# A change to a kernel

A Trainium2 kernel in raw Bass. Each change is traced through the code before it is run; then its result is given, and at the end why.

## The inputs

From the reference program:

~~~python
kernel_name = 'mk_seq_preln_d1_jaxref_r4_4ca510'
~~~

The reference program's inputs, by name, type and shape:

~~~text
L0_attn_hidden_states: float32 [2, 2048, 256]
L0_attn_w_qkv: float32 [768, 256]
L0_attn_b_qkv: float32 [768]
L0_ffn_ln1_w: float32 [256]
L0_ffn_ln1_b: float32 [256]
L0_ffn_ln2_w: float32 [256]
L0_ffn_ln2_b: float32 [256]
L0_ffn_conv_w: float32 [256, 1, 3]
L0_ffn_attn_w: float32 [256, 768]
L0_ffn_proj_w: float32 [256, 256]
L0_ffn_router_w: float32 [256, 4]
L0_ffn_expert_wv: float32 [4, 256, 2048]
L0_ffn_expert_proj: float32 [4, 1024, 256]
~~~

## The kernel

This version passes the check below. Parts that the changes do not touch are left out, as marked.

~~~python
import concourse.bass as bass
from concourse import mybir
from contextlib import ExitStack
FP32 = mybir.dt.float32
BF16 = mybir.dt.bfloat16
FP32R = mybir.dt.float32r
ALU = mybir.AluOpType
ACT = mybir.ActivationFunctionType
AX = mybir.AxisListType
B = 2
T = 2048
C = 256
P = 128
NT = T // P
CH = C // P
H = 16
D = C // H
HG = 4
NG = H // HG
QC = 512
NC = T // QC
TC = QC // P
VW = D + 1
NP = 12
HD = 32
ONES2 = 1.0019378662109375
E4 = 4
F = 4 * C
NE = B * NT + E4 - 1
# ... lines 30 to 33 left out
R_MAX = 3 * D
N = B * NT
class Phase:
    def __init__(self, nc, ctx, tag):
# ... lines 38 to 43 stand in the diff
    def __init__(self, nc, ctx):
        ph = Phase(nc, ctx, "N")
        self.st = ph.sb("st", [P, N, 6], FP32)
        self.mv = ph.sb("mv", [P, N, 2], FP32)
        self.ve = ph.sb("ve", [P, 2, N], FP32)
        self.sd = ph.sb("sd", [P, 2, N], FP32)
        self.rs = ph.sb("rs", [P, 2, N], FP32)
        self.nb = ph.sb("nb", [P, N], FP32)
        self.IDF = ph.sb("IDF", [P, P], FP32)
        self.summed = ph.sem("summed")
        self.var_ready = ph.sem("var_ready")
        self.sd_ready = ph.sem("sd_ready")
        self.loaded = ph.sem("loaded")
        self.x_stored = ph.sem("x_stored")
        self.stk_loaded = [ph.sem(f"stk_loaded{i}") for i in range(2)]
    def add_rows(self, dve, X, n):
        return dve.bn_stats(self.st[:, n, :], X[:, n, :])
    def sum_up(self, dve, b, last):
# ... lines 62 to 68 left out
        dve.tensor_scalar(self.ve[:, 0, t], self.mv[:, t, 1], EPS, None, ALU.add).then_inc(self.var_ready, 1)
        dve.tensor_scalar(self.ve[:, 1, t], self.mv[:, t, 1], 1.0 + EPS, EPS * EPS, ALU.mult, ALU.add).then_inc(self.var_ready, 1)
# ... lines 71 to 74 left out
    def invert(self, dve, b):
        t = slice(NT * b, NT * (b + 1))
        dve.wait_ge(self.sd_ready, b + 1)
        return dve.reciprocal(self.rs[:, :, t], self.sd[:, :, t])
class Projection:
    def __init__(self, nc, ctx):
        ph = Phase(nc, ctx, "PC")
        self.W = ph.ctx.enter_context(nc.sbuf_tensor("WPC", [P, CH, 3 * C], FP32, side="right"))
        self.RC = ph.ctx.enter_context(nc.sbuf_tensor("RCPC", [P, NT, 2, D], FP32, side="right"))
        self.RS = ph.ctx.enter_context(nc.sbuf_tensor("RSPC", [P, NT, 2, D], FP32, side="right"))
        self.LW = ph.ctx.enter_context(nc.sbuf_tensor("LWPC", [P, CH], FP32, side="right"))
        self.LB = ph.ctx.enter_context(nc.sbuf_tensor("LBPC", [P, CH], FP32, side="right"))
        self.CW = ph.ctx.enter_context(nc.sbuf_tensor("CWPC", [P, CH, 3], FP32, side="right"))
        self.N_CONST = 16 * 6
def local_phase(nc, PS, V, X, norm, later, src, w_dram, bias_c, bias_v, even_odd, identf, x_out):
    ctx = ExitStack()
    with ctx:
        ph = Phase(nc, ctx, "A")
        sb, sem = ph.sb, ph.sem
        G = N // TC
        R = 4
        NB = QC // HD
        W = sb("W", [P, CH, 3 * C], FP32)
        IDF = norm.IDF
        BC = sb("BC", [P, 2, CH], FP32)
        BV = sb("BV", [P, C], FP32)
        EO = sb("EO", [P, 2], FP32)
        BQ = sb("BQ", [P, CH], FP32)
        BK = sb("BK", [P, CH, 2], FP32)
        ZB = sb("ZB", [P, QC], BF16)
        st = sb("st", [P, N, 6], FP32)
        mv = sb("mv", [P, N, 2], FP32)
        ve = sb("ve", [P, N], FP32)
        sd = sb("sd", [P, N], FP32)
        rs = sb("rs", [P, N], FP32)
# ... lines 110 to 113 left out
        mx = sb("mx", [P, R * NB], FP32)
        sm = sb("sm", [P, R * NB, HD], FP32)
        pr = sb("pr", [P, 2, R, 2, 2 * CH, P // HD, HD], FP32)
        yT = sb("yT", [P, HG, D, P], FP32)
        rd = sb("rd", [P, 2, TC, HG], FP32)
        yo = sb("yo", [P, 4, HG, TC, D], FP32)
        pT = PS[:, 0, 0:C].rearrange("p (c t) -> p c t", c=CH)
        pQ = PS[:, 1, :]
        pV = PS[:, 2, 0:C]
        pO = PS[:, 3, :]
# ... lines 124 to 126 left out
        consts = sem("consts")
        rows = [sem(f"rows{k}") for k in range(G)]
        ones = sem("ones")
        dch = sem("dch")
# ... lines 131 to 133 left out
        hn_ready = sem("hn_ready")
# ... lines 135 to 140 left out
        s_done = sem("s_done")
# ... lines 142 to 144 left out
        pv_done = sem("pv_done")
        yt_ready = sem("yt_ready")
        y_done = sem("y_done")
        y_ready = sem("y_ready")
# ... lines 149 to 238 left out
            def link(ins):
                chain[0] += 1
                ins.then_inc(dch, 1)
                dve.wait_ge(dch, chain[0])
# ... lines 243 to 283 left out
            def results(u):
                dve.wait_ge(y_done, u + 1)
                o = pY[u % 2].rearrange("p (s j w) -> p s j w", s=TC, j=HG)
                link(dve.reciprocal(rd[:, u % 2, :, :], o[:, :, :, D]))
                if u >= 4:
                    dve.wait_ge(x_ready, u - 3)
                dve.tensor_tensor(yo[:, u % 4, :, :, :].rearrange("p j s d -> p s j d"), o[:, :, :, 0:D],
                                  rd[:, u % 2, :, :].unsqueeze(3).broadcast_to([P, TC, HG, D]), ALU.mult).then_inc(y_ready, 1)
# ... lines 292 to 328 left out
            def transposes(n):
                pe.wait_ge(hn_ready, n + 1)
                if n:
                    pe.wait_ge(ht_ready, n)
                if turned[0]:
                    pe.wait_ge(y_ready, turned[0])
                for c in range(CH):
                    last = pe.transpose(pT[:, c, :], hn[:, n % 4, c * P:(c + 1) * P], IDF[:, :])
                last.then_inc(tp_done, 1)
# ... lines 338 to 416 left out
def project_phase(nc, PS, V, X, norm, con, pt, stacks):
    ctx = ExitStack()
    with ctx:
        ph = Phase(nc, ctx, "PB")
        sb, sem = ph.sb, ph.sem
        W, RC, RS, LW, LB, CW = con.W, con.RC, con.RS, con.LW, con.LB, con.CW
        IDF, mv, rs = norm.IDF, norm.mv, norm.rs
# ... lines 424 to 430 left out
        pT = [PS[:, i, 0:CH * P].rearrange("p (c t) -> p c t", c=CH) for i in (0, 1)]
        pQ = [PS[:, i, :] for i in (2, 3)]
        pV = [PS[:, i, 0:C] for i in (4, 5)]
        pP = [PS[:, i, :].rearrange("p (n t) -> p n t", n=4) for i in (6, 7)]
        zeroed = sem("zeroed")
        dch = sem("dch")
        hn_ready = sem("hn_ready")
# ... lines 438 to 512 left out
            def link(ins):
                chain[0] += 1
                ins.then_inc(dch, 1)
                dve.wait_ge(dch, chain[0])
# ... lines 517 to 584 left out
        def _(pe):
            def transpose_rows(n):
                pe.wait_ge(hn_ready, n + 1)
# ... lines 588 to 592 left out
            def project(n):
                k, i = divmod(n, TC)
                pe.wait_ge(hc_ready, k + 1)
                if n >= 2:
                    pe.wait_ge(ro_ready, n - 1)
                    pe.wait_ge(v_ready, n - 1)
                def rows_of(c):
                    return hc[:, k % 2, c, i * P:(i + 1) * P]
                for c in range(CH):
                    pe.matmul(pQ[n % 2], rows_of(c), W[:, c, 0:2 * C], start=(c == 0), stop=(c == CH - 1))
                for c in range(CH):
                    last = pe.matmul(pV[n % 2], rows_of(c), W[:, c, 2 * C:3 * C], start=(c == 0), stop=(c == CH - 1))
                last.then_inc(qkv_done, 1)
# ... lines 606 to 612 left out
            pe.wait_ge(norm.loaded, con.N_CONST)
# ... lines 614 to 621 left out
def stack_loads(pt, stk, g, c):
    b, hg = divmod(g, NG)
    half, r0 = divmod(hg * HG * D, P)
    t = slice(c * QC, (c + 1) * QC)
    loads = []
    for n in range(len(PARTS_Q)):
        for a in range(2):
            part = (PARTS_Q, PARTS_K)[a][n]
            rows = pt[b, 4 * part + 2 * a + half, r0:r0 + HG * D, t].rearrange("(j x d) t -> x d j t", x=2, d=D)
            for x in range(2):
# ... lines 632 to 638 stand in the diff
        sb, sem = ph.sb, ph.sem
        GG = B * NG
        E = HG
        LEAD = 21
# ... lines 643 to 649 stand in the diff
            n = len(full) + TC
            return [diagonal.pop(0) if not full or i in places(n) else full.pop(0) for i in range(n)]
# ... lines 652 to 655 left out
        STEPS = [(c, kt, max(0, kt - TC * c) * P) for c in CHUNKS
                 for kt in spread(range(TC * c), range(TC * c, TC * (c + 1)), of_steps)]
        PAIRS = [(c, i, k, p) for c in CHUNKS
                 for i, k in spread([(i, k) for i in range(TC) for k in range(c)], [(i, c) for i in reversed(range(TC))], of_pairs)
                 for p in range(HG // 2)]
        NS = len(STEPS)
        assert len(PAIRS) == 2 * NS
        BEGIN = [min(s for s in range(NS) if STEPS[s][0] == c) for c in CHUNKS]
        LAST = [max(s for s in range(NS) if STEPS[s][0] == c) for c in CHUNKS]
        TAKEN = [max(n for n in range(2 * NS) if PAIRS[n][0] == c) // 2 - LEAD for c in CHUNKS]
        MROW = {t + 2: q for q, t in enumerate(TAKEN)}
        RESULT = {s + PVLAG + 2: q for q, s in enumerate(LAST)}
        def width(c, i, k):
            return min(QC, P * (TC * c + i + 1) - QC * k)
        def beside(s):
            items = []
            if 0 <= s + LEAD < NS * GG:
                g, r = divmod(s + LEAD, NS)
                items += [("scores", g, n) for n in (2 * r, 2 * r + 1)]
# ... lines 675 to 694 stand in the diff
        MK = sb("MK", [P, 2, P], FP32R)
# ... lines 696 to 705 stand in the diff
        consts = sem("consts")
        masks = sem("masks")
# ... lines 708 to 714 stand in the diff
        nm_ready = sem("nm_ready")
        nmr_ready = sem("nmr_ready")
        m_loaded = sem("m_loaded")
# ... lines 718 to 726 stand in the diff
        @block.sync
        def _(sp):
            def background(s):
                g, r = divmod(s, NS)
                if r < STACKS and g + 1 < GG:
                    if r == 0 and g + 1 >= NPAR:
                        sp.wait_ge(s_done, E * NS * (g + 2 - NPAR))
                    sp.wait_ge(s_done, max(1, E * s))
                    loads = [load for c in range(NC) for load in stack_loads(pt, stk[(g + 1) % NPAR], g + 1, c)]
                    for dst, rows in loads[r * N_LOAD // STACKS:(r + 1) * N_LOAD // STACKS]:
                        sp.dma_start(dst, rows).then_inc(stk_loaded[(g + 1) % NPAR], 16)
                elif later:
# ... lines 739 to 744 stand in the diff
                sp.wait_ge(nmr_ready, n + 1)
                if g >= NPAR:
                    sp.wait_ge(s_done, E * NS * (g - NPAR + 1))
                if n:
                    sp.wait_ge(m_loaded, 64 * n)
                for e in range(HG):
# ... lines 751 to 781 stand in the diff
                    r = R_BASE[x] + R_MAX
# ... lines 783 to 788 stand in the diff
            act.wait_ge(masks, 3)
            for s in range(NS * GG + PVLAG + 2):
                for e in range(E):
                    if s < NS * GG:
                        off = STEPS[s % NS][2]
                        n = E * s + e
                        act.wait_ge(s_done, n + 1)
                        if n >= NP:
                            act.wait_ge(pv_done, (n - NP) // E + 1)
                        act.activation(PR[:, n % NP, off:QC], pS[n % 3][:, off:QC], ACT.Exp).then_inc(e_done, 1)
                    if e == 0:
                        g, r = divmod(s - PVLAG - 1, NS)
                        if r in LAST and g >= 0:
# ... lines 802 to 816 stand in the diff
                dve.wait_ge(m_put, n + 1)
# ... lines 818 to 848 stand in the diff
                dve.tensor_copy(HV[:, :, :].rearrange("p x t -> p (x t)"), OT[:, 0, 0:2 * P]).then_inc(masks, 1)
                dve.tensor_copy(MQ[:, :, :].rearrange("p x t -> p (x t)"), OT[:, 1, 0:2 * P]).then_inc(masks, 1)
                dve.tensor_copy(MK[:, :, :].rearrange("p x t -> p (x t)"), OT[:, 1, 2 * P:4 * P]).then_inc(masks, 1)
            for kind, g, m in order:
                n = place[kind, g, m]
                if (kind, g, m) == first_masked:
                    put_masks()
                if kind == "scores":
# ... lines 857 to 874 stand in the diff
                w = width(c, i, k)
                out = pM[n % 2]
# ... lines 877 to 880 left out
                if k == c:
# ... lines 882 to 884 left out
                        pe.matmul(out[:, x, w - P:w], HV[r, 0, :], MQ[r, 0, :], start=False, stop=False)
                    for x in range(2):
# ... lines 887 to 910 stand in the diff
                if heads[0] == 0 and r in BEGIN:
                    pe.wait_ge(m_loaded, 64 * (NC * g + CHUNKS.index(c) + 1))
                diagonal = kt >= TC * c
                for e in heads:
# ... lines 915 to 917 left out
                    rows = rows_of(e % 2, R_MAX + 1)
                    last = pe.matmul(pS[n % 3][:, off:QC], stk[g % NPAR][rows, 1, e // 2, kt * P:(kt + 1) * P],
                                     stk[g % NPAR][rows, 0, e // 2, c * QC + off:(c + 1) * QC], start=True, stop=not diagonal)
                    if not diagonal:
                        last.then_inc(s_done, 1)
                if diagonal:
                    for e in heads:
                        rows = rows_of(e % 2, P // 2)
                        pe.matmul(pS[(E * s + e) % 3][:, off:off + P // 2], HV[rows, 0, :], MK[rows, 0, 0:P // 2], start=False, stop=False)
                    for e in heads:
                        rows = rows_of(e % 2, P // 2)
                        pe.matmul(pS[(E * s + e) % 3][:, off:off + P], HV[rows, 1, :], MK[rows, 1, :], start=False, stop=True).then_inc(s_done, 1)
            def weigh(s, half):
                g, r = divmod(s, NS)
                b, hg = divmod(g, NG)
                c, kt, off = STEPS[r]
# ... lines 934 to 940 stand in the diff
                    cols = slice(off, QC)
                    if half:
                        return
                for j in range(HG):
                    last = pe.matmul(pO[HD * j:HD * j + VW, cols], V[:, NT * b + kt, HG * hg + j, :],
                                     PR[:, (E * s + j) % NP, cols], start=r in BEGIN, stop=r in LAST and half == 1)
                if half or r in BEGIN:
                    last.then_inc(pv_done, 1)
            for s in range(FIRST, END):
                if s == 0:
                    pe.wait_ge(ones_put, 16 * 2 * NPAR)
                    pe.wait_ge(zeroed, 1)
                    pe.matmul(pO, ZB[:, 0:P], ZB[:, :], start=True, stop=True)
                items = beside(s)
# ... lines 955 to 967 left out
                if late and not begins:
                    weigh(s - PVLAG, 1)
                for t in items[2:]:
# ... lines 971 to 977 stand in the diff
        sb, sem = ph.sb, ph.sem
# ... lines 979 to 1008 stand in the diff
        var_ready = sem("var_ready")
        sd_ready = sem("sd_ready")
        hn_ready = sem("hn_ready")
        res_ready = sem("res_ready")
# ... lines 1013 to 1015 left out
        l_ready = sem("l_ready")
        stored = sem("stored")
# ... lines 1018 to 1033 stand in the diff
                sp.wait_ge(res_ready, TC * (k + 1))
                sp.dma_start(rows_out[:, t, :], HR[:, t, :]).then_inc(stored, 16)
# ... lines 1036 to 1051 stand in the diff
                    act.wait_ge(var_ready, k + 1)
# ... lines 1053 to 1064 stand in the diff
                    act.wait_ge(h_done, m + 1)
                    if m >= NR:
                        act.wait_ge(l_done, m - NR + 1)
                    for c in range(CH):
                        last = act.activation(hT[:, m % NR, c, :], pH[m % 2][:, c, :], ACT.Identity,
                                              scale=mem.LNW[:, c:c + 1], bias=mem.LNB[:, c:c + 1])
                    last.then_inc(hT_ready, 1)
        @block.vector
        def _(dve):
            chain = [0]
            def link(ins):
                chain[0] += 1
                ins.then_inc(dch, 1)
                dve.wait_ge(dch, chain[0])
            for s in range(N + TC + 1):
# ... lines 1080 to 1089 stand in the diff
                    for n in range(s - TC, s):
                        last = dve.bn_aggr(mv[:, n, :], st[:, n, :])
                    link(last)
                    dve.tensor_scalar(ve[:, t], mv[:, t, 1], EPS, None, ALU.add).then_inc(var_ready, 1)
                m = s - TC - 1
                if m >= 0 and m % TC == 0:
                    t = slice(m, m + TC)
# ... lines 1097 to 1122 stand in the diff
                if m >= 2:
                    pe.wait_ge(hT_ready, m - 1)
                for c in range(CH):
                    last = pe.transpose(pH[m % 2][:, c, :], H2[:, m, c * P:(c + 1) * P], mem.IDF[:, :])
                last.then_inc(h_done, 1)
            def route(m):
                pe.wait_ge(hT_ready, m + 1)
# ... lines 1130 to 1141 stand in the diff
                    route(n - BACK - LAG)
def expert_phase(nc, PS, mem, wp, rows, out):
    ctx = ExitStack()
    with ctx:
        ph = Phase(nc, ctx, "D")
        sb, sem = ph.sb, ph.sem
        LG, WL = mem.LG, mem.WV
# ... lines 1149 to 1164 left out
        base = sb("base", [P, E4], FP32)
# ... lines 1166 to 1168 left out
        place = sb("place", [P, N], FP32)
# ... lines 1170 to 1174 left out
        dst = sb("dst", [P, NE], mybir.dt.uint32)
# ... lines 1176 to 1186 left out
        yo = sb("yo", [P, 2, C], FP32)
# ... lines 1188 to 1198 left out
        dch = sem("dch")
# ... lines 1200 to 1222 left out
        o_stored = mem.o_stored
# ... lines 1224 to 1279 left out
            def link(ins):
                chain[0] += 1
                ins.then_inc(dch, 1)
                dve.wait_ge(dch, chain[0])
# ... lines 1284 to 1344 left out
            def y_out(j):
                dve.wait_ge(d_done, j + 1)
                if j >= 2:
                    dve.wait_ge(o_stored[j % 2], 16 * (j // 2))
                dve.tensor_tensor(yo[:, j % 2, :], pD, xs[:, j % NX, C:2 * C], ALU.add).then_inc(yo_ready, 1)
# ... lines 1350 to 1364 left out
        def _(pe):
            pe.wait_ge(mem.loaded, 16 * mem.n_loads)
            pe.wait_ge(oh_ready, 1)
            pe.matmul(pA, mem.LOWER[:, :], oh2, start=True, stop=True)
            pe.matmul(pB, mem.ONE[:, :], oh2, start=True, stop=True).then_inc(cnt_done, 1)
# ... lines 1370 to 1374 left out
            def rows_in(j):
                pe.wait_ge(xs_loaded[j % NX], 16 * (j // NX + 1))
                if j:
                    pe.wait_ge(xt_ready, j)
                for c in range(CH):
                    last = pe.transpose(pX[:, c, :], xs[:, j % NX, c * P:(c + 1) * P], mem.IDF[:, :])
                last.then_inc(x_tr, 1)
# ... lines 1382 to 1408 left out
            def down(j, e):
                pe.wait_ge(ut_ready, j + 1)
                if j == 0:
                    pe.wait_ge(wp_loaded, 16 * E4)
# ... lines 1413 to 1421 left out
            for j in range(NE):
                e = pe.value_load(eid[0:1, j:j + 1], min_val=0, max_val=E4 - 1)
                up(j, e)
                if j + 1 < NE:
                    rows_in(j + 1)
                if j:
                    down(j - 1, before)
                hidden(j)
# ... lines 1430 to 1475 stand in the diff
            later = [(con.W[:, :, :], wB), (con.RC[:, :, :, :], ropec), (con.RS[:, :, :, :], ropes),
                     (con.LW[:, :], ln1w), (con.LB[:, :], ln1b), (con.CW[:, :, :], cw)]
# ... lines 1478 to 1492 stand in the diff
    import concourse.bacc as bacc
    from concourse.bass_utils import run_bass_kernel_spmd as run
    def lay(name):
        return np.ascontiguousarray(inputs[name])
    def halves(w):
# ... lines 1498 to 1528 left out
    arrays.update({
# ... lines 1530 to 1536 left out
        "tiles": np.arange(NE, dtype=np.float32)[None],
        "one": np.ones((P, P), np.float32),
        "iota": np.ascontiguousarray(np.broadcast_to(np.arange(P, dtype=np.float32)[None], (P, P))),
        "row": np.arange(P, dtype=np.float32)[:, None].copy(),
    })
# ... lines 1542 to 1549 stand in the diff
    res = run(nc, [{k + "_dram": a for k, a in arrays.items()}], core_ids=[0])
    return res.results[0]["out_dram"].reshape(B, T, C)
~~~

## The check

Each version is built for the chip and then run in the instruction-level simulator with its race detector on. The run must end, and the outputs must be finite and agree with the reference within bounds. A version can fail by a data race, a semaphore race, a deadlock, NaN or inf, wrong values, a read of memory that it has not written, or a refusal by the build. The simulator fills memory that was never written with NaN and refuses most reads of bytes that still belong to an earlier tile.

## Change 1, to the kernel above

~~~diff
--- before.py
+++ after.py
@@ -38,6 +38,8 @@
         self.nc, self.ctx, self.tag = nc, ctx, tag
     def sb(self, name, shape, dt):
         return self.ctx.enter_context(self.nc.sbuf_tensor(name + self.tag, shape, dt))
+    def right(self, name, shape, dt):
+        return self.ctx.enter_context(self.nc.sbuf_tensor(name + self.tag, shape, dt, side="right"))
     def sem(self, name):
         return self.ctx.enter_context(self.nc.semaphore(name + self.tag))
 class Norm:
@@ -632,7 +634,46 @@
                 r = R_BASE[x] + n * D
                 loads.append((stk[:, :, :, :].bitcast(FP32)[r:r + D, a, :, t], rows[x]))
     return loads
-def attend_causal(nc, PS, V, norm, stk0, pt, mask_q, mask_k, identb, halves, y_out, early):
+class Results:
+    def __init__(self, nc, ctx, V, dram):
+        ph = Phase(nc, ctx, "Y")
+        self.N = B * NG * NC
+        self.CHUNKS = [2, 0, 3, 1]
+        self.dram = dram
+        self.OT = ph.right("OT", [P, 2, QC], FP32)
+        self.DEN = ph.right("DEN", [P, QC], FP32)
+        self.YT = [V[:, NT * b:NT * (b + 1), :, :].rearrange("p n h w -> p (n h w)")[:, 0:CH * T].rearrange("p (c t) -> p c t", c=CH)
+                   for b in range(B)]
+        self.ready = ph.sem("ready")
+        self.den_free = ph.sem("den_free")
+        self.den_put = ph.sem("den_put")
+        self.stored = [ph.sem(f"stored{i}") for i in range(2)]
+        self.loaded = [[ph.sem(f"loaded{b}{c}") for c in range(NC)] for b in range(B)]
+    def spread(self, sp, n):
+        sp.wait_ge(self.ready, n + 1)
+        sp.wait_ge(self.den_free, n + 1)
+        for j in range(HG):
+            sp.dma_start(self.DEN[HD * j:HD * j + D, :],
+                         self.OT[HD * j + D:HD * j + VW, n % 2, :].unsqueeze(1).broadcast_to([1, D, QC])).then_inc(self.den_put, 16)
+    def divide(self, pool, n):
+        pool.wait_ge(self.den_put, 64 * (n + 1))
+        pool.tensor_tensor(self.OT[:, n % 2, :], self.OT[:, n % 2, :], self.DEN[:, :], ALU.divide).then_inc(self.den_free, 1)
+    def store(self, sp, n):
+        g, q = divmod(n, NC)
+        b, hg = divmod(g, NG)
+        c = self.CHUNKS[q]
+        half, r0 = divmod(hg * HG * D, P)
+        sp.wait_ge(self.den_free, n + 2)
+        for j in range(HG):
+            sp.dma_start(self.dram[b, half, r0 + D * j:r0 + D * (j + 1), c * QC:(c + 1) * QC],
+                         self.OT[HD * j:HD * j + D, n % 2, :]).then_inc(self.stored[n % 2], 16)
+    def wait_stored(self, sp, n):
+        for i in range(2):
+            sp.wait_ge(self.stored[i], 64 * ((n - i + 1) // 2))
+    def load(self, sp, b, f, c):
+        t = slice(c * QC, (c + 1) * QC)
+        sp.dma_start(self.YT[b][:, f, t], self.dram[b, f, :, t]).then_inc(self.loaded[b][c], 16)
+def attend_causal(nc, PS, V, norm, mem, res, stk0, pt, mask_q, mask_k, identb, halves, early):
     ctx = ExitStack()
     with ctx:
         ph = Phase(nc, ctx, "TB")
@@ -643,7 +684,7 @@
         PVLAG = 2
         STACKS = 16
         NPAR = 2
-        NY = 4
+        PAST = 3
         CHUNKS = [2, 0, 3, 1]
         def spread(full, diagonal, places):
             full, diagonal = list(full), list(diagonal)
@@ -675,20 +716,21 @@
             for base in range(s // NS * NS - NS, s // NS * NS + 3 * NS, NS):
                 if 0 <= base < NS * GG and s - base in MROW:
                     items.append(("maxima", base // NS, MROW[s - base]))
-                if 0 <= base < NS * GG and s - base in RESULT:
-                    items.append(("results", base // NS, RESULT[s - base]))
             return items
+        def results_of(s):
+            return [(base // NS, RESULT[s - base]) for base in range(s // NS * NS - NS, s // NS * NS + NS, NS)
+                    if 0 <= base < NS * GG and s - base in RESULT]
         def masked(kind, g, m):
             return kind == "scores" and PAIRS[m][0] == PAIRS[m][2]
-        FIRST, END = -LEAD, NS * GG + PVLAG + 4
+        FIRST, END = -LEAD, NS * GG + PVLAG + 2
         order = [item for s in range(FIRST, END) for item in beside(s)]
         place = {item: n for n, item in enumerate(order)}
+        n_taken = [sum(kind == "scores" for kind, _, _ in order[:n]) for n in range(len(order) + 1)]
+        n_turned = [n - n_taken[n] for n in range(len(order) + 1)]
         stk = [stk0, sb("stk1", [P, 2, HG // 2, T], FP32R)]
         stk32 = [t[:, :, :, :].bitcast(FP32) for t in stk]
         PR = sb("PR", [P, NP, QC], FP32)
-        OT = sb("OT", [P, 2, QC], FP32)
-        YO = sb("YO", [P, NY, TC, HG * D], FP32)
-        IDF = norm.IDF
+        OT, DEN = res.OT, res.DEN
         IDB = sb("IDB", [P, P], BF16)
         HV = sb("HV", [P, 2, P], FP32R)
         MQ = sb("MQ", [P, 2, P], FP32R)
@@ -696,10 +738,8 @@
         ZB = sb("ZB", [P, QC], BF16)
         ON = sb("ON", [1, QC], FP32)
         mx = sb("mx", [P, 2, HG, TC, NC], FP32)
-        mm = sb("mm", [P, HG, TC], FP32)
         nmb = sb("nmb", [P, 2, HG * TC], BF16)
         nmr = sb("nmr", [HG * TC, 2, P], FP32)
-        rden = sb("rden", [P, TC, HG], FP32)
         pM = [PS[:, 2 * i:2 * i + 2, :] for i in range(2)]
         pS = [PS[:, i, :] for i in (4, 5, 6)]
         pO = PS[:, 7, :]
@@ -708,7 +748,6 @@
         zeroed = sem("zeroed")
         on_ready = sem("on_ready")
         ones_put = sem("ones_put")
-        dch = sem("dch")
         stk_loaded = norm.stk_loaded
         m_put = sem("m_put")
         m_got = sem("m_got")
@@ -718,9 +757,6 @@
         s_done = sem("s_done")
         e_done = sem("e_done")
         pv_done = sem("pv_done")
-        ot_ready = sem("ot_ready")
-        y_ready = sem("y_ready")
-        y_stored = [sem(f"y_stored{i}") for i in range(NY)]
         early_done = sem("early_done")
         N_LOAD = 2 * 2 * len(PARTS_Q) * NC
         block = ctx.enter_context(nc.Block())
@@ -739,6 +775,12 @@
                     sp.wait_ge(s_done, E * s)
                     dst, rows = later.pop(0)
                     sp.dma_start(dst, rows).then_inc(early_done, 16)
+                elif constants:
+                    sp.wait_ge(s_done, E * s)
+                    dst, rows = constants.pop(0)
+                    sp.dma_start(dst, rows).then_inc(mem.loaded, 16)
+                elif g > NG and halves_ahead:
+                    values_ahead(s)
             def maxima(g, q):
                 n = NC * g + q
                 c = CHUNKS[q]
@@ -751,31 +793,35 @@
                     r = R_BASE[e % 2] + R_MAX
                     sp.dma_start(stk32[g % NPAR][r:r + 1, 0, e // 2, c * QC:(c + 1) * QC],
                                  nmr[TC * e:TC * (e + 1), n % 2, :]).then_inc(m_loaded, 16)
-            def results(g, q):
-                n = NC * g + q
-                sp.wait_ge(y_ready, n + 1)
-                sp.dma_start(y_out(g // NG, g % NG, CHUNKS[q]), YO[:, n % NY, :, :]).then_inc(y_stored[n % NY], 16)
+            def values_ahead(s):
+                sp.wait_ge(pv_done, NS * NG)
+                res.wait_stored(sp, NC * NG)
+                sp.wait_ge(s_done, E * s)
+                res.load(sp, 0, *halves_ahead.pop(0))
             sp.dma_start(IDB[:, :], identb).then_inc(consts, 16)
             sp.dma_start(OT[:, 0, 0:2 * P].rearrange("p (x t) -> p x t", x=2), halves).then_inc(consts, 16)
             sp.dma_start(OT[:, 1, 0:2 * P].rearrange("p (x t) -> p x t", x=2), mask_q).then_inc(consts, 16)
             sp.dma_start(OT[:, 1, 2 * P:4 * P].rearrange("p (x t) -> p x t", x=2), mask_k).then_inc(consts, 16)
             later = list(early)
             n_early = len(later)
+            constants = list(mem.loads)
+            halves_ahead = [(f, c) for c in range(NC) for f in range(CH)]
             for s in range(FIRST, END):
                 for kind, g, q in beside(s):
                     if kind == "maxima":
                         maxima(g, q)
-                    if kind == "results":
-                        results(g, q)
+                for g, q in results_of(s):
+                    res.spread(sp, NC * g + q)
+                for g, q in results_of(s - PAST):
+                    res.store(sp, NC * g + q)
                 if 0 <= s < NS * GG:
                     background(s)
             sp.wait_ge(early_done, 16 * n_early)
-            for i in range(NY):
-                sp.wait_ge(y_stored[i], 16 * (NC * GG // NY))
         @block.gpsimd
         def _(pool):
             pool.memset(ZB[:, :], 0.0).then_inc(zeroed, 1)
             pool.memset(ON[:, :], 1.0).then_inc(on_ready, 1)
+            pool.memset(DEN[:, :], 1.0).then_inc(res.den_free, 1)
             pool.wait_ge(on_ready, 1)
             for g in range(NPAR):
                 for x in range(2):
@@ -783,6 +829,8 @@
                     pool.dma_start(stk32[g][r:r + 1, 1, :, :].rearrange("o p (n q) -> o (p n) q", q=QC),
                                    ON[:, :].unsqueeze(1).broadcast_to([1, HG // 2 * NC, QC])).then_inc(ones_put, 16)
             pool.wait_ge(ones_put, 16 * 2 * NPAR)
+            for n in range(res.N - 1):
+                res.divide(pool, n)
         @block.scalar
         def _(act):
             act.wait_ge(zeroed, 1)
@@ -802,15 +850,10 @@
                             n = NC * g + LAST.index(r)
                             act.wait_ge(pv_done, NS * g + r + 1)
                             if n >= 2:
-                                act.wait_ge(m_got, place["results", (n - 2) // NC, (n - 2) % NC] + 1)
-                            act.activation(OT[:, n % 2, :], pO, ACT.Copy).then_inc(ot_ready, 1)
+                                act.wait_ge(res.stored[n % 2], 64 * (n // 2))
+                            act.activation(OT[:, n % 2, :], pO, ACT.Copy).then_inc(res.ready, 1)
         @block.vector
         def _(dve):
-            chain = [0]
-            def link(ins):
-                chain[0] += 1
-                ins.then_inc(dch, 1)
-                dve.wait_ge(dch, chain[0])
             def take_scores(g, m, n):
                 c, i, k, p = PAIRS[m]
                 q = NC * g + CHUNKS.index(c)
@@ -818,31 +861,17 @@
                 dve.reduce_max(mx[:, q % 2, 2 * p:2 * p + 2, i, k], pM[n % 2][:, :, 0:width(c, i, k)], AX.X).then_inc(m_got, 1)
             def maxima(g, c, n):
                 q = NC * g + CHUNKS.index(c)
-                dve.wait_ge(m_got, n)
-                link(dve.reduce_max(mm[:, :, :], mx[:, q % 2, :, :, 0:c + 1], AX.X))
-                dve.tensor_scalar(nmb[:, q % 2, :], mm[:, :, :].rearrange("p j i -> p (j i)"), -1.0, None, ALU.mult)\
-                   .then_inc(nm_ready, 1)
-                dve.wait_ge(nm_ready, q + 1)
+                dve.wait_ge(m_got, n_taken[n])
+                if q >= 2:
+                    dve.wait_ge(nmr_ready, q - 1)
+                dve.reduce_max(nmb[:, q % 2, :], mx[:, q % 2, :, :, 0:c + 1].rearrange("p j i k -> p (j i) k"), AX.X).then_inc(nm_ready, 1)
             def take_maxima(g, q, n):
                 q = NC * g + q
                 dve.wait_ge(m_put, n + 1)
                 if q >= 2:
                     dve.wait_ge(m_loaded, 64 * (q - 1))
-                dve.tensor_copy(nmr[:, q % 2, :], pM[n % 2][:, 0, :].bitcast(BF16)[0:HG * TC, 0:P]).then_inc(nmr_ready, 1)
-                dve.wait_ge(nmr_ready, q + 1)
-                dve.sem_inc(m_got, 1)
-            def take_results(g, q, n):
-                q = NC * g + q
-                dve.wait_ge(m_put, n + 1)
-                x = pM[n % 2][:, 0, :].rearrange("p (i j w) -> p i j w", i=TC, j=HG)
-                link(dve.reciprocal(rden[:, :, :], x[:, :, :, D]))
-                if q >= NY:
-                    dve.wait_ge(y_stored[q % NY], 16 * (q // NY))
-                yo = YO[:, q % NY, :, :]
-                dve.tensor_tensor(yo.rearrange("p i (j d) -> p i j d", j=HG), x[:, :, :, 0:D],
-                                  rden[:, :, :].unsqueeze(3).broadcast_to([P, TC, HG, D]), ALU.mult).then_inc(y_ready, 1)
-                dve.wait_ge(y_ready, q + 1)
-                dve.sem_inc(m_got, 1)
+                dve.tensor_scalar(nmr[:, q % 2, :], pM[n % 2][:, 0, :].bitcast(BF16)[0:HG * TC, 0:P], -1.0, None, ALU.mult)\
+                   .then_inc(nmr_ready, 1)
             first_masked = next(item for item in order if masked(*item))
             def put_masks():
                 dve.wait_ge(consts, 64)
@@ -857,18 +886,20 @@
                     take_scores(g, m, n)
                     if m + 1 == 2 * NS or PAIRS[m + 1][0] != PAIRS[m][0]:
                         maxima(g, PAIRS[m][0], n + 1)
-                elif kind == "maxima":
+                else:
                     take_maxima(g, m, n)
-                else:
-                    take_results(g, m, n)
         @block.tensor
         def _(pe):
             def rows_of(x, n):
                 return slice(R_BASE[x], R_BASE[x] + n)
+            def banks_free(n):
+                if n >= 2 and order[n - 2][0] == "scores":
+                    pe.wait_ge(m_got, n_taken[n - 1])
+                elif n >= 2:
+                    pe.wait_ge(nmr_ready, n_turned[n - 1])
             def score_max(g, m, n):
                 c, i, k, p = PAIRS[m]
-                if n >= 2:
-                    pe.wait_ge(m_got, n - 1)
+                banks_free(n)
                 if m == 0:
                     pe.wait_ge(stk_loaded[g % NPAR], 16 * N_LOAD * (g // NPAR + 1))
                 qt = TC * c + i
@@ -887,24 +918,18 @@
                         r = rows_of(x, P // 2)
                         last = pe.matmul(out[:, x, w - P // 2:w], HV[r, 1, :], MQ[r, 1, P // 2:P], start=False, stop=True)
                 last.then_inc(m_put, 1)
-            def transposes(kind, g, q, n):
+            def turn_maxima(g, q, n):
                 q = NC * g + q
-                pe.wait_ge(m_got, n - 1)
-                if kind == "maxima":
-                    pe.wait_ge(nm_ready, q + 1)
-                    pe.wait_ge(consts, 64)
-                    last = pe.transpose(pM[n % 2][:, 0, :].bitcast(BF16)[0:HG * TC, 0:P], nmb[:, q % 2, :], IDB[:, :])
-                else:
-                    pe.wait_ge(ot_ready, q + 1)
-                    for i in range(TC):
-                        last = pe.transpose(pM[n % 2][:, 0, i * P:(i + 1) * P], OT[:, q % 2, i * P:(i + 1) * P], IDF[:, :])
-                last.then_inc(m_put, 1)
+                banks_free(n)
+                pe.wait_ge(nm_ready, q + 1)
+                pe.wait_ge(consts, 64)
+                pe.transpose(pM[n % 2][:, 0, :].bitcast(BF16)[0:HG * TC, 0:P], nmb[:, q % 2, :], IDB[:, :]).then_inc(m_put, 1)
             def item(kind, g, m):
                 n = place[kind, g, m]
                 if kind == "scores":
                     score_max(g, m, n)
                 else:
-                    transposes(kind, g, m, n)
+                    turn_maxima(g, m, n)
             def score(s, heads):
                 g, r = divmod(s, NS)
                 c, kt, off = STEPS[r]
@@ -934,7 +959,7 @@
                 if half == 0:
                     pe.wait_ge(e_done, E * (s + 1))
                     if r in BEGIN:
-                        pe.wait_ge(ot_ready, NC * g + CHUNKS.index(c))
+                        pe.wait_ge(res.ready, NC * g + CHUNKS.index(c))
                 w = (QC - off) // 2
                 cols = slice(off + half * w, off + (half + 1) * w)
                 if r in BEGIN:
@@ -971,7 +996,7 @@
                     item(*t)
                 if begins:
                     weigh(s - PVLAG, 0)
-def router_phase(nc, PS, mem, norm, yB, x1d, projw, rw, ln2w, ln2b, rows_out):
+def router_phase(nc, PS, mem, norm, res, x1d, rows_out):
     ctx = ExitStack()
     with ctx:
         ph = Phase(nc, ctx, "C")
@@ -979,30 +1004,25 @@
         LG = mem.LG
         NR = 4
         LAG, BACK = 2, 9
-        PW = sb("PW", [P, CH, C], FP32)
-        RW = sb("RW", [P, CH, E4], FP32)
-        YY = sb("YY", [P, N, C], FP32)
+        NV = 16
+        PW, RW = mem.PW, mem.RW
+        YY = sb("YY", [P, NV, C], FP32)
         HR = sb("HR", [P, N, 2 * C], FP32)
         H2 = HR[:, :, 0:C]
         RES = HR[:, :, C:2 * C]
-        yT = sb("yT", [P, NR, CH, P], FP32)
         hT = sb("hT", [P, NR, CH, P], FP32)
         st = sb("st", [P, N, 6], FP32)
         mv = sb("mv", [P, N, 2], FP32)
         ve = sb("ve", [P, N], FP32)
         sd = sb("sd", [P, N], FP32)
         rs = sb("rs", [P, N], FP32)
-        pT = [PS[:, i, 0:C].rearrange("p (c t) -> p c t", c=CH) for i in (0, 1)]
-        pH = [PS[:, i, 0:C].rearrange("p (c t) -> p c t", c=CH) for i in (2, 3)]
-        pP = [PS[:, i, 0:C] for i in (4, 5)]
+        NP_ = 4
+        pP = [PS[:, i, 0:C] for i in range(NP_)]
+        pH = [PS[:, i, 0:C].rearrange("p (c t) -> p c t", c=CH) for i in (4, 5)]
         pL = PS[:, 6, 0:N * E4]
         NL = N // TC
-        consts = sem("consts")
-        y_loaded = [sem(f"y_loaded{i}") for i in range(NL)]
         x1_loaded = [sem(f"x1_loaded{i}") for i in range(NL)]
         y0_ready = sem("y0_ready")
-        t_done = sem("t_done")
-        T_ready = sem("T_ready")
         p_done = sem("p_done")
         dch = sem("dch")
         y1_ready = sem("y1_ready")
@@ -1018,16 +1038,23 @@
         block = ctx.enter_context(nc.Block())
         @block.sync
         def _(sp):
-            sp.dma_start(PW[:, :, :], projw).then_inc(consts, 16)
-            for k in range(NL + 1):
-                if k < NL:
-                    t = slice(TC * k, TC * (k + 1))
-                    sp.dma_start(YY[:, t, :], yB[:, t, :]).then_inc(y_loaded[k], 16)
-                if k:
-                    t = slice(TC * (k - 1), TC * k)
-                    sp.dma_start(RES[:, t, :], x1d[:, t, :]).then_inc(x1_loaded[k - 1], 16)
-            for dst, s in mem.loads:
-                sp.dma_start(dst, s).then_inc(mem.loaded, 16)
+            def rows_in(k):
+                t = slice(TC * k, TC * (k + 1))
+                sp.dma_start(RES[:, t, :], x1d[:, t, :]).then_inc(x1_loaded[k], 16)
+            rows_in(0)
+            rows_in(1)
+            res.wait_stored(sp, res.N - 1)
+            for f in range(CH):
+                res.load(sp, 1, f, 0)
+            res.store(sp, res.N - 1)
+            rows_in(2)
+            rows_in(3)
+            res.wait_stored(sp, res.N)
+            for c in range(1, NC):
+                for f in range(CH):
+                    res.load(sp, 1, f, c)
+                rows_in(NC + c - 1)
+            rows_in(NL - 1)
             for k in range(NL):
                 t = slice(TC * k, TC * (k + 1))
                 sp.wait_ge(hn_ready, TC * (k + 1))
@@ -1036,16 +1063,14 @@
             sp.wait_ge(stored, 16 * NL)
         @block.gpsimd
         def _(pool):
+            res.divide(pool, res.N - 1)
             for n in range(N):
                 pool.wait_ge(x1_loaded[n // TC], 16)
                 pool.wait_ge(y1_ready, n + 1)
-                pool.tensor_tensor(RES[:, n, :], RES[:, n, :], YY[:, n, :], ALU.add).then_inc(res_ready, 1)
+                pool.tensor_tensor(RES[:, n, :], RES[:, n, :], YY[:, n % NV, :], ALU.add).then_inc(res_ready, 1)
         @block.scalar
         def _(act):
-            act.dma_start(RW[:, :, :], rw).then_inc(consts, 16)
-            act.dma_start(mem.LNW[:, :], ln2w).then_inc(consts, 16)
-            act.dma_start(mem.LNB[:, :], ln2b).then_inc(consts, 16)
-            act.wait_ge(consts, 64)
+            act.wait_ge(mem.loaded, 16 * mem.n_loads)
             for n in range(N + BACK):
                 k, i = divmod(n - BACK + 2, TC)
                 if i == 0 and 0 <= k < NL:
@@ -1053,12 +1078,11 @@
                     t = slice(TC * k, TC * (k + 1))
                     act.activation(sd[:, t], ve[:, t], ACT.Sqrt).then_inc(sd_ready, 1)
                 if n < N:
-                    act.wait_ge(t_done, n + 1)
-                    if n >= NR:
-                        act.wait_ge(p_done, n - NR + 1)
-                    act.activation(yT[:, n % NR, :, :], pT[n % 2], ACT.Copy).then_inc(T_ready, 1)
                     act.wait_ge(x1_loaded[n // TC], 16)
-                    act.activation(YY[:, n, :], RES[:, n, :], ACT.Identity, scale=norm.rs[:, 0, n:n + 1],
+                    if n >= NV:
+                        act.wait_ge(hn_ready, n - NV + 1)
+                        act.wait_ge(res_ready, n - NV + 1)
+                    act.activation(YY[:, n % NV, :], RES[:, n, :], ACT.Identity, scale=norm.rs[:, 0, n:n + 1],
                                    bias=norm.nb[:, n:n + 1]).then_inc(y0_ready, 1)
                 m = n - BACK
                 if m >= 0:
@@ -1080,10 +1104,10 @@
                 if s < N:
                     dve.wait_ge(p_done, s + 1)
                     dve.wait_ge(y0_ready, s + 1)
-                    dve.tensor_tensor(YY[:, s, :], pP[s % 2], YY[:, s, :], ALU.add).then_inc(y1_ready, 1)
+                    dve.tensor_tensor(YY[:, s % NV, :], pP[s % NP_], YY[:, s % NV, :], ALU.add).then_inc(y1_ready, 1)
                 if 0 <= s - 1 < N:
                     dve.wait_ge(y1_ready, s)
-                    last = dve.bn_stats(st[:, s - 1, :], YY[:, s - 1, :])
+                    last = dve.bn_stats(st[:, s - 1, :], YY[:, (s - 1) % NV, :])
                 if 0 < s <= N and s % TC == 0:
                     t = slice(s - TC, s)
                     link(last)
@@ -1097,26 +1121,20 @@
                     dve.wait_ge(sd_ready, m // TC + 1)
                     link(dve.reciprocal(rs[:, t], sd[:, t]))
                 if 0 <= m < N:
-                    dve.tensor_scalar(H2[:, m, :], YY[:, m, :], mv[:, m, 0:1], rs[:, m:m + 1], ALU.subtract, ALU.mult)\
+                    dve.tensor_scalar(H2[:, m, :], YY[:, m % NV, :], mv[:, m, 0:1], rs[:, m:m + 1], ALU.subtract, ALU.mult)\
                        .then_inc(hn_ready, 1)
             dve.wait_ge(l_done, N)
             dve.tensor_copy(LG[:, :, :].rearrange("p n e -> p (n e)"), pL).then_inc(l_ready, 1)
             dve.wait_ge(l_ready, 1)
         @block.tensor
         def _(pe):
-            def transposes(n):
-                pe.wait_ge(y_loaded[n // TC], 16)
-                if n >= 2:
-                    pe.wait_ge(T_ready, n - 1)
+            def project(n):
+                b, i = divmod(n, NT)
+                pe.wait_ge(res.loaded[b][i // TC], 16 * CH)
+                if n >= NP_:
+                    pe.wait_ge(y1_ready, n - NP_ + 1)
                 for c in range(CH):
-                    last = pe.transpose(pT[n % 2][:, c, :], YY[:, n, c * P:(c + 1) * P], mem.IDF[:, :])
-                last.then_inc(t_done, 1)
-            def project(n):
-                pe.wait_ge(T_ready, n + 1)
-                if n >= 2:
-                    pe.wait_ge(y1_ready, n - 1)
-                for c in range(CH):
-                    last = pe.matmul(pP[n % 2], yT[:, n % NR, c, :], PW[:, c, :], start=(c == 0), stop=(c == CH - 1))
+                    last = pe.matmul(pP[n % NP_], res.YT[b][:, c, i * P:(i + 1) * P], PW[:, c, :], start=(c == 0), stop=(c == CH - 1))
                 last.then_inc(p_done, 1)
             def transposes_back(m):
                 pe.wait_ge(hn_ready, m + 1)
@@ -1130,12 +1148,10 @@
                 for c in range(CH):
                     last = pe.matmul(pL[:, E4 * m:E4 * (m + 1)], hT[:, m % NR, c, :], RW[:, c, :], start=(c == 0), stop=(c == CH - 1))
                 last.then_inc(l_done, 1)
-            pe.wait_ge(consts, 64)
+            pe.wait_ge(mem.loaded, 16 * mem.n_loads)
             for n in range(N + BACK + LAG):
                 if n < N:
-                    transposes(n)
-                if 0 <= n - LAG < N:
-                    project(n - LAG)
+                    project(n)
                 if 0 <= n - BACK < N:
                     transposes_back(n - BACK)
                 if n - BACK - LAG >= 0:
@@ -1430,46 +1446,41 @@
                 before = e
             down(NE - 1, before)
 class Memory:
-    pass
-def expert_layer(nc, PS, WV, norm, yB, x1d, projw, rw, ln2w, ln2b, wp, rank, reset, lower, tiles, one, iota, row, rows, out, o_stored):
-    ctx = ExitStack()
-    with ctx:
+    def __init__(self, nc, ctx, norm, o_stored, projw, rw, ln2w, ln2b, rank, reset, lower, tiles, one, iota, row):
         ph = Phase(nc, ctx, "M")
-        mem = Memory()
-        mem.LNW = ph.sb("LNW", [P, CH], FP32)
-        mem.LNB = ph.sb("LNB", [P, CH], FP32)
-        mem.LG = ph.sb("LG", [P, N, E4], FP32)
-        mem.WV = WV
-        mem.o_stored = o_stored
-        mem.IDF = norm.IDF
-        mem.RANK = ph.sb("RANK", [P, E4], FP32)
-        mem.RESET = ph.sb("RESET", [P, E4 * N], FP32)
-        mem.LOWER = ph.sb("LOWER", [P, P], FP32)
-        mem.ONE = ph.sb("ONE", [P, P], FP32)
-        mem.IOTA = ph.sb("IOTA", [P, P], FP32)
-        mem.ROW = ph.sb("ROW", [P, 1], FP32)
-        mem.TILE = ph.sb("TILE", [1, NE], FP32)
-        mem.loaded = ph.sem("loaded")
-        loads = [(mem.RANK[:, :], rank), (mem.RESET[:, :], reset), (mem.LOWER[:, :], lower),
-                 (mem.ONE[:, :], one), (mem.TILE[:, :], tiles), (mem.IOTA[:, :], iota), (mem.ROW[:, :], row)]
-        mem.n_loads = len(loads)
-        mem.loads = loads
-        def across(t):
-            return t.rearrange("(n p) c -> p n c", p=P)
-        router_phase(nc, PS, mem, norm, across(yB), across(x1d), projw, rw, ln2w, ln2b, across(rows))
-        expert_phase(nc, PS, mem, wp, rows, out)
+        self.LNW = ph.right("LNW", [P, CH], FP32)
+        self.LNB = ph.right("LNB", [P, CH], FP32)
+        self.PW = ph.right("PW", [P, CH, C], FP32)
+        self.RW = ph.right("RW", [P, CH, E4], FP32)
+        self.LG = ph.right("LG", [P, N, E4], FP32)
+        self.IDF = norm.IDF
+        self.RANK = ph.right("RANK", [P, E4], FP32)
+        self.RESET = ph.right("RESET", [P, E4 * N], FP32)
+        self.LOWER = ph.right("LOWER", [P, P], FP32)
+        self.ONE = ph.right("ONE", [P, P], FP32)
+        self.IOTA = ph.right("IOTA", [P, P], FP32)
+        self.ROW = ph.right("ROW", [P, 1], FP32)
+        self.TILE = ph.right("TILE", [1, NE], FP32)
+        self.o_stored = o_stored
+        self.loaded = ph.sem("loaded")
+        self.loads = [(self.PW[:, :, :], projw), (self.RW[:, :, :], rw), (self.LNW[:, :], ln2w), (self.LNB[:, :], ln2b),
+                      (self.RANK[:, :], rank), (self.RESET[:, :], reset), (self.LOWER[:, :], lower),
+                      (self.ONE[:, :], one), (self.TILE[:, :], tiles), (self.IOTA[:, :], iota), (self.ROW[:, :], row)]
+        self.n_loads = len(self.loads)
 def build(nc, x, wA, bAc, bAv, eo, ln1w, ln1b, cw, wB, ropec, ropes, mqk, mkq, identf, identb, halves, projw, rw, ln2w, ln2b, wv, wp,
-          rank, reset, lower, tiles, one, iota, row, ptB, x1d, yB, hr, out):
+          rank, reset, lower, tiles, one, iota, row, ptB, x1d, yT, hr, out):
     with ExitStack() as ctx:
         PS = ctx.enter_context(nc.psum_tensor("PS", [P, 8, QC], FP32))
         o_stored = [ctx.enter_context(nc.semaphore(f"o_stored{i}")) for i in range(2)]
         def batch(t):
             r = t.rearrange("(b i p) c -> b p i c", b=B, p=P)
             return lambda b: r[b]
-        y_rows = yB.rearrange("(b c i s) (g w) -> b g c s i w", b=B, c=NC, i=TC, g=NG)
+        def across(t):
+            return t.rearrange("(n p) c -> p n c", p=P)
         norm = Norm(nc, ctx)
+        values = ctx.enter_context(ExitStack())
+        V = values.enter_context(nc.sbuf_tensor("V", [P, N, H, VW], FP32))
         inner = ctx.enter_context(ExitStack())
-        V = inner.enter_context(nc.sbuf_tensor("V", [P, N, H, VW], FP32))
         with ExitStack() as front:
             X = front.enter_context(nc.sbuf_tensor("X", [P, N, C], FP32, side="right"))
             con = Projection(nc, front)
@@ -1478,15 +1489,19 @@
             local_phase(nc, PS, V, X, norm, later, batch(x), wA, bAc, bAv, eo, identf, batch(x1d))
             stk0 = inner.enter_context(nc.sbuf_tensor("stk0", [P, 2, HG // 2, T], FP32R))
             project_phase(nc, PS, V, X, norm, con, ptB, lambda c: stack_loads(ptB, stk0, 0, c))
+        mem = Memory(nc, ctx, norm, o_stored, projw, rw, ln2w, ln2b, rank, reset, lower, tiles, one, iota, row)
         WV = ctx.enter_context(nc.sbuf_tensor("WV", [P, E4 * CH * 2 * F], FP32R, side="right"))
         step = CH * 2 * F
         WV32 = WV[:, :].bitcast(FP32)
         early = [(WV32[:, e * step + c * 2 * F + k * QC:e * step + c * 2 * F + (k + 1) * QC], wv[e][:, c, k * QC:(k + 1) * QC])
                  for e in range(E4) for c in range(CH) for k in range(2 * F // QC)]
-        attend_causal(nc, PS, V, norm, stk0, ptB, mqk, mkq, identb, halves, lambda b, g, c: y_rows[b, g, c],
-                      early)
+        mem.WV = WV
+        res = Results(nc, values, V, yT)
+        attend_causal(nc, PS, V, norm, mem, res, stk0, ptB, mqk, mkq, identb, halves, early)
         inner.close()
-        expert_layer(nc, PS, WV, norm, yB, x1d, projw, rw, ln2w, ln2b, wp, rank, reset, lower, tiles, one, iota, row, hr, out, o_stored)
+        router_phase(nc, PS, mem, norm, res, across(x1d), across(hr))
+        values.close()
+        expert_phase(nc, PS, mem, wp, hr, out)
 def kernel(**inputs):
     import ml_dtypes
     import numpy as np
@@ -1542,8 +1557,8 @@
     nc = bacc.Bacc("TRN2", target_bir_lowering=False, num_devices=1)
     args = [nc.dram_tensor(k + "_dram", a.shape, mybir.dt.from_np(a.dtype), kind="ExternalInput").ap() for k, a in arrays.items()]
     args.append(nc.dram_tensor("ptB_dram", (B, 8, P, T), FP32, kind="Internal").ap())
-    for k, rows in (("x1d", B * T), ("yB", B * T), ("hr", B * T)):
-        args.append(nc.dram_tensor(k + "_dram", (rows, 2 * C if k == "hr" else C), FP32, kind="Internal").ap())
+    for k, shape in (("x1d", (B * T, C)), ("yT", (B, CH, P, T)), ("hr", (B * T, 2 * C))):
+        args.append(nc.dram_tensor(k + "_dram", shape, FP32, kind="Internal").ap())
     o = nc.dram_tensor("out_dram", (B * T, C), FP32, kind="ExternalOutput").ap()
     args.append(o)
     build(nc, *args)
~~~

### Trace

1. Hunks in order.
- `Phase.right`: SBUF allocation from the right.
- `Results`: OT, DEN, YT views into V, sems `ready`, `den_free`, `den_put`, `stored[2]`, `loaded[2][4]`, and spread/divide/store/load.
- `attend_causal`: results items leave `beside`; END loses 2; `n_taken`/`n_turned` appear; YO, mm, rden and `dch` go.
- SP background gains constants and `values_ahead`; Pool gains the DEN memset and 31 divides; ACT waits on `stored`.
- DVE: one `reduce_max` into bf16 `nmb`, negation moved to `nmr`. PE: `banks_free`, `res.ready`.
- `router_phase`: no y transposes, YY becomes a ring of 16, pP has 4 banks, PW/RW come from `mem`.
- `Memory`, `build`, DRAM `yT` [B, CH, P, T]: new lifetimes and names.

2. Sizes: H=16, D=16, VW=17, NT=16, GG=8, `res.N`=32. Steps per group are 12+4+16+8, so NS=40; LAST is 11, 15, 31, 39; END=324.

3. SBUF in attention, bytes per partition. Left: norm 2432, V 34816, stk0 32768, stk1 32768, PR 24576, IDB 256, HV/MQ/MK 3072, ZB 1024, ON 2048, mx 512, nmb 64, nmr 1024, in all 135360. Right: WV 65536, OT 4096, DEN 2048, Memory 4816 (PW 2048, RW 32, LG 512, RESET 512, LOWER/ONE/IOTA 1536, the rest 176), in all 76496. The total is 211856. The Trainium skill's SBUF page leaves about 208 KiB = 212992 after descriptor scratch. The margin is about 1,000 bytes; rounding six small tiles up to 32 bytes costs about 110. It fits narrowly.

4. Router space: 2432+34816+76496+YY 16384+HR 65536+hT 4096+1408 = 201168, fits. In the expert phase V, OT and DEN are closed and PW/RW add 2080; its total cannot be formed from the printed lines. Stack order: `inner.close()` drops stk0, router tiles come and go, then `values.close()` drops DEN, OT (right top) and V (left top). Last in, first out holds.

5. Result chain, n=0. The DEN memset makes `den_free` 1. ACT copies pO to OT[0], `ready` 1. SP spread waits `ready`≥1 and `den_free`≥1, then four DMAs bring `den_put` to 64. Divide waits 64 and makes `den_free` 2; store waits `den_free`≥2 and makes `stored[0]` 64. n=1: spread waits `den_free`≥2, so DEN is not overwritten under divide 0. n=2: ACT waits `stored[0]`≥64 before rewriting OT[0]. Each wait counts DMAs all issued before the next batch on that semaphore, as the DMA page's full-count rule needs.

6. Does the divide meet NaN or zero? DEN is 1.0 outside rows HD*j..+15. Rows 17..31 of each quadrant in pO were zeroed by the `ZB` matmul and never addressed later, so they give 0/1. Row HD*j+16 divides by 1. Both inputs and the output are in SBUF, legal for GpSimd, and each core handles its own partitions. The [1,16,512] source against [16,512] has equal counts; the `nmr` DMA already pairs [4,128] with [1,512].

7. Last trips. n=30 spreads at 280+31+4=315 and stores at 318. n=31 spreads at 323, inside END; its store would be 326, outside. Pool divides 0..30 here and 31 in the router, whose SP then runs `store(31)` waiting `den_free`≥33 = 1+32. Counts agree.

8. Does `values_ahead` overwrite live V or read unwritten yT? It starts at g=5, r≥16. Slots: g=0 takes 24 of 32 `later`, g=1 the other 8 and all 11 constants, g=5 the 8 halves. It waits `pv_done`≥160, batch 0's steps. `wait_stored(16)` asks 512 on both semaphores. Could n=16's store fill the first? ACT writes OT for n=16 only after `stored[0]`≥512, so that store is issued later. YT takes 4096 of the 4352 floats of its half of V.

9. Maxima path. Scores alone now raise `m_got`. `banks_free(n)` waits `n_taken[n-1]`, counting item n-2 if it is a score; otherwise `nmr_ready`≥`n_turned[n-1]`. Both cover the reader of pM[n%2]. `maxima` waits all mx writes through `n_taken[n+1]`.

10. The removed `link` ordered reading mx before its reuse. Does q's first write race `maxima(q-2)`? PE turns q-2 after `nm_ready`≥q-1, and DVE waits that turn's `m_put` in `take_maxima(q-2)`, two steps into chunk q-1, which has at least four. This lands before q's scores, so the order stands. nmb reuse is held by `nmr_ready`≥q-1, nmr reuse by `m_loaded`. Values: bf16(max) negated equals bf16(-max). A bf16 output of a max carries no running sum; whether the builder objects is not printed.

11. SP liveness: spread at LAST+4 follows ACT's copy at LAST+3; divide depends only on SP and Pool. The earlier `y_ready` wait sat at the same step. No cycle appears.

12. Router inputs. `wait_stored(31)` asks 1024 and 960, all but n=31, which is chunk 1 of group 7; only chunk 0 loads before it. `wait_stored(32)` then asks 1024 and 1024. RES loads are 0,1,2,3, then 4,5,6, then 7: all eight. PE and ACT wait `mem.loaded`≥176 = 16*11.

13. YY ring. ACT at n=16 waits `hn_ready`≥1 and `res_ready`≥1. DVE normalises m=0 at s=5 using the Sqrt at ACT n=7. At n=31 it needs `hn_ready`≥16: m=15 at s=20, Sqrt k=3 at ACT n=19. No deadlock. Slot readers (bn_stats, H2, Pool add) are covered. pP[n%4] waits `y1_ready`≥n-3. Banks 0-3, 4-5 and 6 are disjoint.

14. Projection: YT rows are channels 64*hg+16*j+d, V's head order, columns are tokens; lhsT [128,128] with PW gives `y @ PW`. `loaded[b][i//4]`≥32 covers both halves.

15. No fault found. The riskiest new access is the load over batch 0 of V, closed by `sp.wait_ge(pv_done, NS * NG)`; remaining doubt is the narrow space margin and the bf16 `reduce_max`. A pass is forecast.

Verdict before the run: it passes the check (chance of passing: 79 in 100).

### Result

The version was refused by the build.

~~~text
AssertionError: tensor_tensor on nc.gpsimd: divide with in0 dt.float32, in1 dt.float32 and out dt.float32 has no Pool-engine datapath: with a floating-point out the Pool engine runs only pow, or add, subtract and mult on floating-point inputs (neuron-cc: NCC_IBIR766 "the Pool engine only supports pow/add/subtract/mult for float TensorTensor", or NCC_IXCG966 / NCC_IXCG083 when in0 is a 32- or 64-bit integer); use nc.vector.tensor_tensor
  line 1500, in build: attend_causal(nc, PS, V, norm, mem, res, stk0, ptB, mqk, mkq, identb, halves, early)
  line 820, in attend_causal: @block.gpsimd
  line 833, in _: res.divide(pool, n)
  line 660, in divide: pool.tensor_tensor(self.OT[:, n % 2, :], self.OT[:, n % 2, :], self.DEN[:, :], ALU.divide).then_inc(self.den_free, 1)
~~~

## Trying a fix

The message says that `tensor_tensor` on `nc.gpsimd` has no datapath for `divide` with a floating-point output: Pool offers only pow, add, subtract and mult there. `divide` in `Results` issues `ALU.divide` on OT and DEN, all FP32, and `attend_causal` calls it on `pool` for n=0 to 30. Change 1 added it. Trace step 6 asked only where the operands lie and what their values are, not whether Pool has this operation. The router repeats the slip with `res.divide(pool, res.N - 1)`. A repair needs an engine that can divide, with the same `den_put` and `den_free` counts. Vector is the engine that the message names, and both operands start at partition 0 of SBUF. Its queue also frees PE's banks, so each divide must stand after the items of a step at which its spread can already run: one step after `res.spread`.

~~~diff
--- before.py
+++ after.py
@@ -830,6 +830,4 @@
                                    ON[:, :].unsqueeze(1).broadcast_to([1, HG // 2 * NC, QC])).then_inc(ones_put, 16)
             pool.wait_ge(ones_put, 16 * 2 * NPAR)
-            for n in range(res.N - 1):
-                res.divide(pool, n)
         @block.scalar
         def _(act):
@@ -879,14 +877,17 @@
                 dve.tensor_copy(MQ[:, :, :].rearrange("p x t -> p (x t)"), OT[:, 1, 0:2 * P]).then_inc(masks, 1)
                 dve.tensor_copy(MK[:, :, :].rearrange("p x t -> p (x t)"), OT[:, 1, 2 * P:4 * P]).then_inc(masks, 1)
-            for kind, g, m in order:
-                n = place[kind, g, m]
-                if (kind, g, m) == first_masked:
-                    put_masks()
-                if kind == "scores":
-                    take_scores(g, m, n)
-                    if m + 1 == 2 * NS or PAIRS[m + 1][0] != PAIRS[m][0]:
-                        maxima(g, PAIRS[m][0], n + 1)
-                else:
-                    take_maxima(g, m, n)
+            for s in range(FIRST, END):
+                for kind, g, m in beside(s):
+                    n = place[kind, g, m]
+                    if (kind, g, m) == first_masked:
+                        put_masks()
+                    if kind == "scores":
+                        take_scores(g, m, n)
+                        if m + 1 == 2 * NS or PAIRS[m + 1][0] != PAIRS[m][0]:
+                            maxima(g, PAIRS[m][0], n + 1)
+                    else:
+                        take_maxima(g, m, n)
+                for g, q in results_of(s - 1):
+                    res.divide(dve, NC * g + q)
         @block.tensor
         def _(pe):
@@ -1064,5 +1065,4 @@
         @block.gpsimd
         def _(pool):
-            res.divide(pool, res.N - 1)
             for n in range(N):
                 pool.wait_ge(x1_loaded[n // TC], 16)
@@ -1101,4 +1101,5 @@
                 ins.then_inc(dch, 1)
                 dve.wait_ge(dch, chain[0])
+            res.divide(dve, res.N - 1)
             for s in range(N + TC + 1):
                 if s < N:
~~~

Vector can divide. Spread 30 is at step 315 and its divide at 316; spread 31 is at 323, so its divide would be at 324, outside END, and runs in the router. Counts stay whole. The new risk is a cycle: Vector waits on a spread, which needs PE only for earlier steps, whose bank readers already stand before the divide. The next store is two steps later, the next spread at least three. The bf16 `reduce_max` and the expert-phase space remain open. Chance of passing: 77 in 100.

The patched version was refused by the build.

~~~text
DOES NOT COMPILE: (TensorTensor: I-9953)Source Kernel "kernel:"File "kernel.py",line 660 [INTERNAL_ERROR] [NCC_IXCG966] Instruction engine check failed (DVE)
 6# 0x000055B55F9D459B in bin/walrus_driver
[cut]
~~~

### A second try, on top of the first

The first try was right about Pool, and that refusal is gone, but its patch fell short. Line 660, still the `ALU.divide` `tensor_tensor` in `Results.divide`, is now refused for DVE: NCC_IXCG966 "Instruction engine check failed (DVE)". The rest of the message is cut. The operands are FP32 SBUF views of equal shape, and Vector `tensor_tensor` appears elsewhere only with `mult` and `add`, so the two-tensor divide is likely what fails. Following the first message's advice to move engine was not enough. A repair must remove that operation: Vector's `reciprocal`, already used in `invert` and in `results` of `local_phase`, turns DEN into 1/DEN, and `ALU.mult` applies it. The product reads what Vector has just written, so a semaphore wait must part the two, as `link` does elsewhere. `divide` is the one place, serving both phases.

~~~diff
--- before.py
+++ after.py
@@ -648,4 +648,5 @@
         self.den_free = ph.sem("den_free")
         self.den_put = ph.sem("den_put")
+        self.inverted = ph.sem("inverted")
         self.stored = [ph.sem(f"stored{i}") for i in range(2)]
         self.loaded = [[ph.sem(f"loaded{b}{c}") for c in range(NC)] for b in range(B)]
@@ -656,7 +657,9 @@
             sp.dma_start(self.DEN[HD * j:HD * j + D, :],
                          self.OT[HD * j + D:HD * j + VW, n % 2, :].unsqueeze(1).broadcast_to([1, D, QC])).then_inc(self.den_put, 16)
-    def divide(self, pool, n):
-        pool.wait_ge(self.den_put, 64 * (n + 1))
-        pool.tensor_tensor(self.OT[:, n % 2, :], self.OT[:, n % 2, :], self.DEN[:, :], ALU.divide).then_inc(self.den_free, 1)
+    def divide(self, dve, n):
+        dve.wait_ge(self.den_put, 64 * (n + 1))
+        dve.reciprocal(self.DEN[:, :], self.DEN[:, :]).then_inc(self.inverted, 1)
+        dve.wait_ge(self.inverted, n + 1)
+        dve.tensor_tensor(self.OT[:, n % 2, :], self.OT[:, n % 2, :], self.DEN[:, :], ALU.mult).then_inc(self.den_free, 1)
     def store(self, sp, n):
         g, q = divmod(n, NC)
~~~

Both operations appear on Vector elsewhere in the kernel. `inverted` counts 1 to 32, one per call, across both phases. DEN rows that no spread writes stay 1/1 = 1, and the others are rewritten before each reciprocal; `den_free` still rises only after the product. The cost is one more semaphore and a rounding. The compiler has been reached, so the Bass build has placed its tiles; a race or a deadlock in the new order is still untested. Chance of passing: 80 in 100.

The patched version passed the check.

The run confirms that the two-step form builds and passes; the patched version was not run on a chip. The fault is cured, but Pool loses the whole normalisation, although the first message allows mult there, and Vector's queue now waits for each spread. "appears elsewhere only with `mult` and `add`" holds for printed lines and guesses at the rest. "asked only where the operands lie and what their values are" is false: step 6 also compared DMA element counts. The first try's "Vector can divide." is false for this two-tensor instruction, and its "A repair needs an engine that can divide" is false too, since a reciprocal and a product are enough. The second try's cost leaves out one more Vector instruction and one more wait per result. No printed division remains.

## Why change 1 failed

The rule comes from the two messages: neither engine's build takes this float32 two-tensor divide, Pool by an assertion while the block is traced and Vector by the compiler's engine check. That the operation is what the second one refused is borne out by the last run, where a reciprocal and a product on Vector build. Before the change, `take_results` protected these lines: it ran `dve.reciprocal`, waited through `link`, and multiplied on Vector. The router's call would have met the same rule.

On a chip. The build refuses this version, so no program exists and nothing reaches a chip.

The trace in hindsight. Step 6 went wrong. It says "Both inputs and the output are in SBUF, legal for GpSimd, and each core handles its own partitions." Step 6 tests memory placement, partitions and denominator values, and assumes that the operation exists on Pool. No step checked the operation against the engine, and the first try repeated the omission for Vector.

The printed code gave a warning. The old normalisation used `dve.reciprocal` followed by a DVE multiply, and `results(u)` in the local phase does the same. The Pool `tensor_tensor` in the router uses `ALU.add`. The change introduced a new pairing of engine and operation.

Steps 5, 7 and 11 counted on the divide running, and step 15, whose "No fault found" is false, named the space margin and the bf16 `reduce_max` as the doubts. The patched version keeps that `reduce_max` and the tile sizes and passes, so neither was a fault for this check. Step 3 miscounted one detail: five small tiles of `Memory` need rounding up to 32 bytes, not six (`LNW`, `LNB`, `RANK`, `ROW` and `TILE`, 112 bytes in all), which does not change its conclusion.

To carry over. When a change moves elementwise work to another engine or brings in a new operation, check the ALU operation together with the engine and the operand dtypes, separately from memory space and shape. Here a float `tensor_tensor` with divide was refused on GpSimd and on Vector alike, while a Vector reciprocal, a wait and a mult passed.
